# DMA lane placement in the first-chunk prologue of a hand-scheduled Mamba scan and Hadamard FFN kernel

A Trainium2 kernel in Tile, reviewed for correctness before it was run.

## The reference

~~~python
import numpy as np
import jax
import jax.numpy as jnp
def _softmax(x, axis=-1):
    return jax.nn.softmax(x, axis=axis)
def _gelu(x):
    return jax.nn.gelu(x, approximate=True)
def _silu(x):
    return jax.nn.silu(x)
def _sigmoid(x):
    return jax.nn.sigmoid(x)
def _layernorm(x, axis=-1, eps=1e-05):
    m = jnp.mean(x, axis=axis, keepdims=True)
    v = jnp.var(x, axis=axis, keepdims=True)
    return (x - m) / jnp.sqrt(v + eps)
def _scatter_add(tgt, idx, src, axis=0):
    return tgt.at[idx].add(src)
def _segment_sum(src, seg, n):
    return jax.ops.segment_sum(src, seg, n)
kernel_name = 'mk_seq_preln_d1_jaxref_r8_28c167'
def setup_inputs(seed: int=0):
    np.random.seed(seed)
    _w = jnp.asarray
    def _L0_attn_setup():
        import jax, jax.numpy as jnp
        import numpy as np
        D_MODEL = 256
        D_INNER = 256
        D_XB = 64
        D_STATE = 32
        DT_RANK = 128
        D_FF = 704
        BATCH = 2
        SEQ = 128
        EPS = 1e-05
        def _rmsnorm(x, w):
            var = jnp.mean(jnp.square(x), axis=-1, keepdims=True)
            return x * jax.lax.rsqrt(var + EPS) * w
        def _selective_scan(x, dt, A, B, C):
            b, l, g, p = x.shape
            n = A.shape[-1]
            def step(h, inp):
                x_t, dt_t, B_t, C_t = inp
                dA = jnp.exp(dt_t[..., None] * A)
                h = dA * h + (dt_t * x_t)[..., None] * B_t[:, :, None, :]
                y = jnp.einsum('bgpn,bgn->bgp', h, C_t)
                return (h, y)
            h0 = jnp.zeros((b, g, p, n), x.dtype)
            xs = tuple((jnp.moveaxis(a, 1, 0) for a in (x, dt, B, C)))
            _, ys = jax.lax.scan(step, h0, xs)
            return jnp.moveaxis(ys, 0, 1)
        def _mamba(u, in_proj_w, dt_proj_w, dt_proj_b, A_log, D_param, out_proj_w):
            b, l, _ = u.shape
            zxbcdt = u @ in_proj_w.T
            splits = np.cumsum([D_INNER, D_XB, D_XB, D_INNER]).tolist()
            z, x, Bc, Cc, dt_raw = jnp.split(zxbcdt, splits, axis=-1)
            dt = jax.nn.softplus(dt_raw @ dt_proj_w.T + dt_proj_b)
            g = D_INNER // D_STATE
            g_kv = D_XB // D_STATE
            rep = g // g_kv
            x = jnp.repeat(x.reshape(b, l, g_kv, D_STATE), rep, axis=2)
            Bm = jnp.repeat(Bc.reshape(b, l, g_kv, D_STATE), rep, axis=2)
            Cm = Cc.reshape(b, l, g, D_STATE)
            A = -jnp.exp(A_log).reshape(g, D_STATE, D_STATE)
            dt = dt.reshape(b, l, g, D_STATE)
            y = _selective_scan(x, dt, A, Bm, Cm).reshape(b, l, D_INNER)
            y = y + x.reshape(b, l, D_INNER) * D_param
            y = y * jax.nn.silu(z)
            return y @ out_proj_w.T
        def _forward(hidden_states, in_proj_w, dt_proj_w, dt_proj_b, A_log, D_param, out_proj_w, gate_w, up_w, down_w, norm1_w, norm2_w):
            h = hidden_states + _mamba(_rmsnorm(hidden_states, norm1_w), in_proj_w, dt_proj_w, dt_proj_b, A_log, D_param, out_proj_w)
            xn = _rmsnorm(h, norm2_w)
            mlp = jax.nn.silu(xn @ gate_w.T) * (xn @ up_w.T) @ down_w.T
            return h + mlp
        key = jax.random.key(seed)
        ks = jax.random.split(key, 8)
        s = lambda k, shape, scale=0.02: jax.random.normal(k, shape, jnp.float32) * scale
        proj_dim = 2 * D_INNER + 2 * D_XB + DT_RANK
        return {'hidden_states': jax.random.normal(ks[0], (BATCH, SEQ, D_MODEL), jnp.float32), 'in_proj_w': s(ks[1], (proj_dim, D_MODEL)), 'dt_proj_w': s(ks[2], (D_INNER, DT_RANK)), 'dt_proj_b': jnp.full((D_INNER,), -4.6, jnp.float32), 'A_log': jnp.log(jnp.tile(jnp.arange(1, D_STATE + 1, dtype=jnp.float32), (D_INNER, 1))), 'D_param': jnp.ones((D_INNER,), jnp.float32), 'out_proj_w': s(ks[3], (D_MODEL, D_INNER)), 'gate_w': s(ks[4], (D_FF, D_MODEL)), 'up_w': s(ks[5], (D_FF, D_MODEL)), 'down_w': s(ks[6], (D_MODEL, D_FF)), 'norm1_w': jnp.ones((D_MODEL,), jnp.float32), 'norm2_w': jnp.ones((D_MODEL,), jnp.float32)}
    _L0_attn_in = _L0_attn_setup()
    def _L0_ffn_setup():
        import jax, jax.numpy as jnp
        import numpy as np
        B, S, D, H = (4, 256, 256, 1024)
        def fwht(x):
            orig_shape = x.shape
            n = orig_shape[-1]
            x = x.reshape(-1, n)
            h = 1
            while h < n:
                xb = x.reshape(-1, n // (2 * h), 2, h)
                a = xb[:, :, 0, :]
                b = xb[:, :, 1, :]
                x = jnp.stack([a + b, a - b], axis=2).reshape(-1, n)
                h *= 2
            scale = jnp.asarray(1.0 / np.sqrt(n), dtype=x.dtype)
            return (x * scale).reshape(orig_shape)
        key = jax.random.key(seed)
        kx, k1, k2, k3 = jax.random.split(key, 4)
        x = jax.random.normal(kx, (B, S, D), dtype=jnp.float32)
        W1 = jax.random.normal(k1, (H, D), dtype=jnp.float32) * (1.0 / np.sqrt(D))
        W2 = jax.random.normal(k2, (D, H), dtype=jnp.float32) * (1.0 / np.sqrt(H))
        W3 = jax.random.normal(k3, (H, D), dtype=jnp.float32) * (1.0 / np.sqrt(D))
        return {'x': x, 'W1': W1, 'W2': W2, 'W3': W3}
    _L0_ffn_in = _L0_ffn_setup()
    _d = {'L0_attn_hidden_states': _L0_attn_in['hidden_states'], 'L0_attn_in_proj_w': _L0_attn_in['in_proj_w'], 'L0_attn_dt_proj_w': _L0_attn_in['dt_proj_w'], 'L0_attn_dt_proj_b': _L0_attn_in['dt_proj_b'], 'L0_attn_A_log': _L0_attn_in['A_log'], 'L0_attn_D_param': _L0_attn_in['D_param'], 'L0_attn_out_proj_w': _L0_attn_in['out_proj_w'], 'L0_attn_gate_w': _L0_attn_in['gate_w'], 'L0_attn_up_w': _L0_attn_in['up_w'], 'L0_attn_down_w': _L0_attn_in['down_w'], 'L0_attn_norm1_w': _L0_attn_in['norm1_w'], 'L0_attn_norm2_w': _L0_attn_in['norm2_w'], 'L0_ffn_W1': _L0_ffn_in['W1'], 'L0_ffn_W2': _L0_ffn_in['W2'], 'L0_ffn_W3': _L0_ffn_in['W3']}
    _x0 = _d['L0_attn_hidden_states']
    _d['L0_attn_hidden_states'] = jax.random.normal(jax.random.fold_in(jax.random.key(seed), 1), (4, 1024, 256), dtype=_x0.dtype)
    del _x0
    return _d
def reference(L0_attn_hidden_states, L0_attn_in_proj_w, L0_attn_dt_proj_w, L0_attn_dt_proj_b, L0_attn_A_log, L0_attn_D_param, L0_attn_out_proj_w, L0_attn_gate_w, L0_attn_up_w, L0_attn_down_w, L0_attn_norm1_w, L0_attn_norm2_w, L0_ffn_W1, L0_ffn_W2, L0_ffn_W3):
    def _L0_attn_ref(hidden_states, in_proj_w, dt_proj_w, dt_proj_b, A_log, D_param, out_proj_w, gate_w, up_w, down_w, norm1_w, norm2_w):
        import jax, jax.numpy as jnp
        import numpy as np
        D_MODEL = 256
        D_INNER = 256
        D_XB = 64
        D_STATE = 32
        DT_RANK = 128
        D_FF = 704
        BATCH = 2
        SEQ = 128
        EPS = 1e-05
        def _rmsnorm(x, w):
            var = jnp.mean(jnp.square(x), axis=-1, keepdims=True)
            return x * jax.lax.rsqrt(var + EPS) * w
        def _selective_scan(x, dt, A, B, C):
            b, l, g, p = x.shape
            n = A.shape[-1]
            def step(h, inp):
                x_t, dt_t, B_t, C_t = inp
                dA = jnp.exp(dt_t[..., None] * A)
                h = dA * h + (dt_t * x_t)[..., None] * B_t[:, :, None, :]
                y = jnp.einsum('bgpn,bgn->bgp', h, C_t)
                return (h, y)
            h0 = jnp.zeros((b, g, p, n), x.dtype)
            xs = tuple((jnp.moveaxis(a, 1, 0) for a in (x, dt, B, C)))
            _, ys = jax.lax.scan(step, h0, xs)
            return jnp.moveaxis(ys, 0, 1)
        def _mamba(u, in_proj_w, dt_proj_w, dt_proj_b, A_log, D_param, out_proj_w):
            b, l, _ = u.shape
            zxbcdt = u @ in_proj_w.T
            splits = np.cumsum([D_INNER, D_XB, D_XB, D_INNER]).tolist()
            z, x, Bc, Cc, dt_raw = jnp.split(zxbcdt, splits, axis=-1)
            dt = jax.nn.softplus(dt_raw @ dt_proj_w.T + dt_proj_b)
            g = D_INNER // D_STATE
            g_kv = D_XB // D_STATE
            rep = g // g_kv
            x = jnp.repeat(x.reshape(b, l, g_kv, D_STATE), rep, axis=2)
            Bm = jnp.repeat(Bc.reshape(b, l, g_kv, D_STATE), rep, axis=2)
            Cm = Cc.reshape(b, l, g, D_STATE)
            A = -jnp.exp(A_log).reshape(g, D_STATE, D_STATE)
            dt = dt.reshape(b, l, g, D_STATE)
            y = _selective_scan(x, dt, A, Bm, Cm).reshape(b, l, D_INNER)
            y = y + x.reshape(b, l, D_INNER) * D_param
            y = y * jax.nn.silu(z)
            return y @ out_proj_w.T
        def _forward(hidden_states, in_proj_w, dt_proj_w, dt_proj_b, A_log, D_param, out_proj_w, gate_w, up_w, down_w, norm1_w, norm2_w):
            h = hidden_states + _mamba(_rmsnorm(hidden_states, norm1_w), in_proj_w, dt_proj_w, dt_proj_b, A_log, D_param, out_proj_w)
            xn = _rmsnorm(h, norm2_w)
            mlp = jax.nn.silu(xn @ gate_w.T) * (xn @ up_w.T) @ down_w.T
            return h + mlp
        return _forward(hidden_states, in_proj_w, dt_proj_w, dt_proj_b, A_log, D_param, out_proj_w, gate_w, up_w, down_w, norm1_w, norm2_w)
    def _L0_ffn_ref(x, W1, W2, W3):
        import jax, jax.numpy as jnp
        import numpy as np
        B, S, D, H = (4, 256, 256, 1024)
        def fwht(x):
            orig_shape = x.shape
            n = orig_shape[-1]
            x = x.reshape(-1, n)
            h = 1
            while h < n:
                xb = x.reshape(-1, n // (2 * h), 2, h)
                a = xb[:, :, 0, :]
                b = xb[:, :, 1, :]
                x = jnp.stack([a + b, a - b], axis=2).reshape(-1, n)
                h *= 2
            scale = jnp.asarray(1.0 / np.sqrt(n), dtype=x.dtype)
            return (x * scale).reshape(orig_shape)
        up_gate = jnp.einsum('bsd,hd->bsh', x, W1)
        up_lin = jnp.einsum('bsd,hd->bsh', x, W3)
        hidden = jax.nn.silu(up_gate) * up_lin
        hidden = fwht(hidden)
        out = jnp.einsum('bsh,dh->bsd', hidden, W2)
        return out
    x = L0_attn_hidden_states
    x = x + _L0_attn_ref(_layernorm(x, axis=-1), L0_attn_in_proj_w, L0_attn_dt_proj_w, L0_attn_dt_proj_b, L0_attn_A_log, L0_attn_D_param, L0_attn_out_proj_w, L0_attn_gate_w, L0_attn_up_w, L0_attn_down_w, L0_attn_norm1_w, L0_attn_norm2_w)
    x = x + _L0_ffn_ref(_layernorm(x, axis=-1), L0_ffn_W1, L0_ffn_W2, L0_ffn_W3)
    return x
_drawn_inputs = setup_inputs
def setup_inputs(seed=0):
    import zlib
    import numpy as np
    out = dict(_drawn_inputs(seed))
    spreads = {'L0_attn_dt_proj_b': (-4.599999904632568, 0.6),
     'L0_attn_D_param': (1.0, 0.6),
     'L0_attn_norm1_w': (1.0, 0.6),
     'L0_attn_norm2_w': (1.0, 0.6)}
    factors = {'L0_attn_in_proj_w': 5.19,
     'L0_attn_dt_proj_w': 8.0,
     'L0_attn_A_log': 8.0,
     'L0_attn_out_proj_w': 4.884,
     'L0_attn_gate_w': 21.813,
     'L0_attn_up_w': 19.537,
     'L0_attn_down_w': 19.649,
     'L0_ffn_W1': 8.0,
     'L0_ffn_W2': 8.0,
     'L0_ffn_W3': 8.0}
    for name, (base, spread) in spreads.items():
        noise = np.random.default_rng([zlib.crc32(name.encode()), seed]).standard_normal(out[name].shape)
        drawn = base * np.exp(spread * noise) if base else spread * noise
        out[name] = jnp.asarray(drawn.astype(out[name].dtype))
    for name, factor in factors.items():
        out[name] = (out[name] * factor).astype(out[name].dtype)
    return out
~~~

## The kernel before

This version produced NaN or inf:

~~~text
NonfiniteError: cd_215 has 65536 nan elements, 100%
~~~

~~~python
from collections import defaultdict
from contextlib import ExitStack
from functools import partial
import concourse.bass as bass
import concourse.tile as tile
from concourse import mybir
from concourse._compat import with_exitstack
F32 = mybir.dt.float32
AF = mybir.ActivationFunctionType
ALU = mybir.AluOpType
PSUM = bass.MemoryType.PSUM
DRAM = bass.MemoryType.DRAM
P = 128
BATCH, SEQ, DM = 4, 1024, 256
DFF = 704
HID = 1024
T = 512
TT = T // P
EPS = 1e-5
CZ, CXB, CC, CDT = 0, 256, 384, 640
@with_exitstack
def tile_block(ctx: ExitStack, tc: tile.TileContext, a, out):
    nc = tc.nc
    wp = ctx.enter_context(tc.tile_pool(name="w", bufs=1))
    p1 = ctx.enter_context(tc.tile_pool(name="p1", bufs=1))
    p2 = ctx.enter_context(tc.tile_pool(name="p2", bufs=2))
    p3 = ctx.enter_context(tc.tile_pool(name="p3", bufs=3))
    pda = ctx.enter_context(tc.tile_pool(name="pda", bufs=4))
    sm = ctx.enter_context(tc.tile_pool(name="sm", bufs=4))
    dr = ctx.enter_context(tc.tile_pool(name="dr", bufs=2, space=DRAM))
    ps_b = ctx.enter_context(tc.tile_pool(name="ps_b", bufs=1, space=PSUM))
    ps_x = ctx.enter_context(tc.tile_pool(name="ps_x", bufs=1, space=PSUM))
    ps_y = ctx.enter_context(tc.tile_pool(name="ps_y", bufs=1, space=PSUM))
    ps_m = ctx.enter_context(tc.tile_pool(name="ps_m", bufs=4, space=PSUM))
    ctx.enter_context(tc.manual_schedule())
    def dense_psum():
        return ps_m.tile([P, T], F32, tag="dense", name="dense")
    def load(name, shape, src, dtype=F32):
        t = wp.tile(shape, dtype, tag=name, name=name)
        nc.sync.dma_start(out=t, in_=src)
        return t
    def load_x(u):
        u["x"] = p3.tile([P, TT, DM], F32, tag="x", name="x")
        b, c = u["b"], u["c"]
        nc.sync.dma_start(
            out=u["x"], in_=a["x"][b, c * T : (c + 1) * T, :].rearrange("(t p) d -> p t d", p=P)
        )
    us = [{"b": b, "c": c} for b in range(BATCH) for c in range(SEQ // T)]
    load_x(us[0])
    ident = load("ident", [P, P], a["ident"])
    n1 = load("n1", [P, 2], a["n1"])
    win = load("win", [P, 2, 768], a["win"].rearrange("(k p) f -> p k f", p=P))
    dtw = load("dtw", [P, DM], a["dtw"])
    dtb = load("dtb", [P, 2], a["dtb"])
    nega = load("nega", [P, 64], a["alog"])
    n2 = load("n2", [P, 2], a["n2"])
    dpar = load("dpar", [P, 2], a["dpar"])
    rsel = load("rsel", [P, 8, 32], a["rsel"])
    mhalf = wp.tile([P, TT], F32, tag="mhalf", name="mhalf")
    nc.vector.memset(mhalf, -0.5)
    w2h = wp.tile([P, 8, DM], F32, tag="w2h", name="w2h")
    W = {}
    def load_weights():
        W["wo"] = load("wo", [P, 2, DM], a["wo"].rearrange("(k p) f -> p k f", p=P))
        W["wg"] = load("wg", [P, 2, DFF], a["wg"].rearrange("(k p) f -> p k f", p=P))
        W["wu"] = load("wu", [P, 2, DFF], a["wu"].rearrange("(k p) f -> p k f", p=P))
        wd = W["wd"] = wp.tile([P, 6, DM], F32, tag="wd", name="wd")
        nc.sync.dma_start(
            out=wd[:, 0:5, :], in_=a["wd"][0:640, :].rearrange("(k p) f -> p k f", p=P)
        )
        nc.sync.dma_start(out=wd[0:64, 5, :], in_=a["wd"][640:DFF, :])
        W["had"] = load("had", [P, P], a["had"])
        big = W["big"] = p1.tile([P, 8, T], F32, tag="big", name="w2big")
        nc.sync.dma_start(out=big[:, :, 0:DM], in_=a["w2"].rearrange("(k p) f -> p k f", p=P))
    def load_weights2():
        W["w1"] = load("w1", [P, 2, HID], a["w1"].rearrange("(k p) f -> p k f", p=P))
        W["w3"] = load("w3", [P, 2, HID], a["w3"].rearrange("(k p) f -> p k f", p=P))
    load_x(us[1])
    def scale_win():
        for k in range(2):
            nc.vector.tensor_scalar(win[:, k, :], win[:, k, :], n1[:, k : k + 1], None, ALU.mult)
    def scale_weights():
        wo, wg, wu, wd = (W[n] for n in ("wo", "wg", "wu", "wd"))
        nc.vector.tensor_scalar(wo, wo, 0.5, None, ALU.mult)
        for k in range(2):
            nc.vector.tensor_scalar(wg[:, k, :], wg[:, k, :], n2[:, k : k + 1], None, ALU.mult)
            nc.vector.tensor_scalar(wu[:, k, :], wu[:, k, :], n2[:, k : k + 1], None, ALU.mult)
        nc.vector.tensor_scalar(wd[:, 0:5, :], wd[:, 0:5, :], 0.5, None, ALU.mult)
        nc.vector.tensor_scalar(wd[0:64, 5, :], wd[0:64, 5, :], 0.5, None, ALU.mult)
    def hadamard(step):
        big = W["big"]
        src, dst = big[:, :, 0:DM], big[:, :, DM:T]
        if step % 2:
            src, dst = dst, src
        h = 1 << step
        for lo in range(8):
            if lo & h:
                continue
            nc.gpsimd.tensor_tensor(dst[:, lo, :], src[:, lo, :], src[:, lo + h, :], ALU.add)
            nc.gpsimd.tensor_tensor(dst[:, lo + h, :], src[:, lo, :], src[:, lo + h, :], ALU.subtract)
    def hadamard_end(k):
        pw = dense_psum().rearrange("p (k d) -> p k d", k=2)
        for j in range(2):
            nc.tensor.matmul(
                pw[:, j, :], lhsT=W["had"], rhs=W["big"][:, k + j, DM:T], start=True, stop=True
            )
        nc.scalar.mul(w2h[:, k : k + 2, :], pw, 1.0 / 64.0)
    def row_stats(u, src, ts, centred=True):
        if 0 in ts:
            u["mv"] = sm.tile([P, 2, TT], F32, tag="mv", name="mv")
        for t in ts:
            junk = p1.tile([P, DM], F32, tag="junk", name="junk")
            nm, ms = u["mv"][:, 0, t : t + 1], u["mv"][:, 1, t : t + 1]
            if centred:
                nc.scalar.activation(
                    junk, src[:, t, :], AF.Identity, scale=-1.0 / (16 * DM), accum_out=nm
                )
            nc.scalar.activation(
                junk,
                src[:, t, :],
                AF.Square,
                bias=nm if centred else 0.0,
                scale=1.0 / 16,
                accum_out=ms,
            )
    def rsqrt_eps(dst, var):
        nc.gpsimd.tensor_scalar(dst, var, EPS, 1.0, ALU.add, ALU.mult)
        nc.gpsimd.tensor_tensor(dst, dst, mhalf, ALU.pow)
    def scaled_rows(dst, src, scale, bias, ts):
        for t in ts:
            nc.scalar.activation(
                dst[:, t, :],
                src[:, t, :],
                AF.Identity,
                bias=bias[:, t : t + 1] if bias is not None else 0.0,
                scale=scale[:, t : t + 1],
            )
    def transposes(u, src):
        u["pt"] = [dense_psum() for _ in range(2)]
        for k in range(2):
            for t in range(TT):
                nc.tensor.transpose(
                    u["pt"][k][:, t * P : (t + 1) * P], src[:, t, k * P : (k + 1) * P], ident
                )
    def transposed(u, name):
        u[name] = p3.tile([P, 2, T], F32, tag="T", name=name)
        for k in range(2):
            nc.scalar.copy(u[name][:, k, :], u["pt"][k])
    def project(w, col, n, src):
        dst = dense_psum()
        for k in range(2):
            nc.tensor.matmul(
                dst[:n],
                lhsT=w[:, k, col : col + n],
                rhs=src[:, k, :],
                start=(k == 0),
                stop=(k == 1),
            )
        return dst
    todo = defaultdict(lambda: defaultdict(list))
    def at(tick, lane, fn, *args):
        todo[tick][lane].append(partial(fn, *args))
    def run(tick, lane):
        for fn in todo[tick].pop(lane, ()):
            fn()
    def gated(tick, u, dst, wa, wb, col, n, src):
        g = {}
        def pe():
            g["pg"] = project(W[wa], col, n, u[src])
            g["pu"] = project(W[wb], col, n, u[src])
        def act():
            g["th"] = p2.tile([P, T], F32, tag="th", name="th")
            g["up"] = p2.tile([P, T], F32, tag="up", name="up")
            nc.scalar.activation(g["th"][:n], g["pg"][:n], AF.Tanh, scale=0.5)
            nc.scalar.copy(g["up"][:n], g["pu"][:n])
        def dve():
            nc.vector.scalar_tensor_tensor(
                g["th"][:n], g["th"][:n], 1.0, g["pg"][:n], ALU.add, ALU.mult
            )
        def pool():
            nc.gpsimd.tensor_tensor(u[dst[0]][:n, dst[1], :], g["th"][:n], g["up"][:n], ALU.mult)
        at(tick, "PE", pe)
        at(tick + 1, "ACT", act)
        at(tick + 1, "DVE", dve)
        at(tick + 1 + tick % 2, "POOL", pool)
    def add_rows(tick, u, lhs, rhs, per_tick, lane="PE"):
        po = {}
        def pe(t):
            if t % 2 == 0:
                po[t // 2] = dense_psum().rearrange("p (t d) -> p t d", t=2)
            left, right = lhs(), rhs()
            n = len(left)
            for k in range(n):
                nc.tensor.matmul(
                    po[t // 2][:, t % 2, :],
                    lhsT=left[k][:, t * P : (t + 1) * P],
                    rhs=right[k],
                    start=(k == 0),
                    stop=(k == n - 1),
                )
        def add(i):
            hr = u["hr"][:, 2 * i : 2 * i + 2, :]
            nc.vector.tensor_tensor(hr, hr, po[i], ALU.add)
        for t in range(TT):
            at(tick + t // per_tick, lane, pe, t)
            if t % 2:
                at(tick + t // per_tick + 1, "DVE", add, t // 2)
    def pre(u, H):
        s = {}
        def small():
            s["small"] = t = sm.tile([P, 5, TT], F32, tag="s", name="s")
            r1, q, var = t[:, 0, :], t[:, 2, :], u["mv"][:, 1, :]
            rsqrt_eps(r1, var)
            nc.gpsimd.tensor_tensor(q, var, r1, ALU.mult)
            nc.gpsimd.tensor_tensor(q, q, r1, ALU.mult)
            rsqrt_eps(q, q)
        def small_end():
            r1, nm1, q, rr, nmr = (s["small"][:, i, :] for i in range(5))
            nm16 = u["mv"][:, 0, :]
            nc.gpsimd.tensor_tensor(rr, r1, q, ALU.mult)
            nc.gpsimd.tensor_tensor(nmr, nm16, rr, ALU.mult)
            nc.gpsimd.tensor_scalar(nmr, nmr, 16.0, None, ALU.mult)
            nc.gpsimd.tensor_tensor(nm1, nm16, r1, ALU.mult)
            nc.gpsimd.tensor_scalar(nm1, nm1, 16.0, None, ALU.mult)
            u["r1"], u["nm1"], s["rr"], s["nmr"] = r1, nm1, rr, nmr
        def un(ts):
            if 0 in ts:
                s["un"] = p1.tile([P, TT, DM], F32, tag="tok", name="un")
            scaled_rows(s["un"], u["x"], s["rr"], s["nmr"], ts)
        def pe_x():
            s["px"] = project(win, CXB, P, u["ut"])
            s["pr"] = project(win, CDT, P, u["ut"])
        def act_x():
            s["xb"] = p2.tile([P, T], F32, tag="tmp", name="xb")
            nc.scalar.copy(s["xb"], s["px"])
            s["raw"] = p2.tile([P, T], F32, tag="tmp", name="raw")
            nc.scalar.copy(s["raw"], s["pr"])
        def dma_xb():
            u["xbd"] = dr.tile([P, T], F32, tag="xbd", name="xbd")
            nc.sync.dma_start(out=u["xbd"], in_=s["xb"])
        def dma_xr(kv):
            if kv == 0:
                u["xr"] = p2.tile([P, 2, T], F32, tag="xr", name="xr")
            for b in range(4):
                rows = u["xbd"][32 * kv + 8 * b : 32 * kv + 8 * b + 8, :]
                nc.sync.dma_start(
                    out=u["xr"][32 * b : 32 * b + 32, kv, :],
                    in_=rows.unsqueeze(0).broadcast_to([4, 8, T]),
                )
        def pe_dt():
            s["pv"] = [dense_psum() for _ in range(2)]
            for h in range(2):
                nc.tensor.matmul(
                    s["pv"][h], lhsT=dtw[:, h * P : (h + 1) * P], rhs=s["raw"], start=True, stop=True
                )
        def act_v(hs):
            if 0 in hs:
                for n in ("e", "vp", "dt"):
                    s[n] = [p2.tile([P, T], F32, tag=n, name=n) for _ in range(2)]
                u["dtd"] = dr.tile([2, 32, 4, T], F32, tag="dtd", name="dtd")
                u["ud"] = dr.tile([2, 32, 4, T], F32, tag="ud", name="ud")
            for h in hs:
                bias = dtb[:, h : h + 1]
                nc.scalar.activation(s["e"][h], s["pv"][h], AF.Abs, bias=bias)
                nc.scalar.activation(s["vp"][h], s["pv"][h], AF.Relu, bias=bias)
        def act_e(hs):
            for h in hs:
                nc.scalar.activation(s["e"][h], s["e"][h], AF.Exp, scale=-1.0)
        def act_ln(hs):
            for h in hs:
                nc.scalar.activation(s["dt"][h], s["e"][h], AF.Ln, bias=1.0)
        def dve_w(h):
            s["w1m"] = p1.tile([P, T], F32, tag="w1m", name="w1m")
            nc.vector.tensor_scalar(s["w1m"], s["e"][h], 1.0, -1.0, ALU.add, ALU.add)
        def minus_w(h, eng):
            eng.tensor_tensor(s["e"][h], s["e"][h], s["w1m"], ALU.subtract)
        def plus_e(h, eng):
            eng.tensor_tensor(s["dt"][h], s["dt"][h], s["e"][h], ALU.add)
        def make_dt(h, eng):
            dt = s["dt"][h]
            eng.tensor_tensor(dt, dt, s["vp"][h], ALU.add)
        def dma_dt(h):
            nc.sync.dma_start(out=u["dtd"][h].rearrange("m b t -> b m t"), in_=s["dt"][h])
        def make_u(h, eng):
            eng.tensor_tensor(s["e"][h], s["dt"][h], u["xr"][:, h, :], ALU.mult)
        def dma_u(h):
            nc.sync.dma_start(out=u["ud"][h].rearrange("m b t -> b m t"), in_=s["e"][h])
        def pe_c(h):
            s["pc"] = project(win, CC + h * P, P, u["ut"])
        def act_c(h):
            if h == 0:
                u["cd"] = dr.tile([2, P, T], F32, tag="cd", name="cd")
            s["cc"] = p2.tile([P, T], F32, tag="tmp", name="cc")
            nc.scalar.copy(s["cc"], s["pc"])
        def dma_c(h):
            nc.sync.dma_start(out=u["cd"][h], in_=s["cc"])
        def pe_z(h):
            s["pz"] = project(win, CZ + h * P, P, u["ut"])
        def act_z(h):
            if h == 0:
                u["zs"] = p2.tile([P, 2, T], F32, tag="zs", name="zs")
            nc.scalar.activation(u["zs"][:, h, :], s["pz"], AF.Tanh, scale=0.5)
        def dve_z(h):
            zs = u["zs"][:, h, :]
            nc.vector.scalar_tensor_tensor(zs, zs, 1.0, s["pz"], ALU.add, ALU.mult)
        if H == 0:
            at(-45, "ACT", row_stats, u, u["x"], range(TT))
            at(-39, "POOL", small)
            at(-37, "POOL", small_end)
            at(-32, "ACT", un, range(TT))
            at(-30, "PE", lambda: transposes(u, s["un"]))
            at(-30, "ACTend", transposed, u, "ut")
            at(-24, "PE", pe_x)
            at(-23, "ACT", act_x)
            at(-23, "SP", dma_xb)
            at(-22, "SP", dma_xr, 0)
            at(-16, "PE", pe_dt)
            at(-16, "PE", pe_c, 0)
            at(-15, "PE", pe_z, 0)
            at(-15, "ACT", act_v, (0,))
            at(-15, "ACT", act_e, (0,))
            at(-15, "ACT", act_ln, (0,))
            at(-14, "DVE", dve_w, 0)
            for fn in (minus_w, plus_e, make_dt, make_u):
                at(-13, "DVE", fn, 0, nc.vector)
            at(-13, "SP", dma_dt, 0)
            at(-13, "SP", dma_u, 0)
            at(-12, "ACT", act_c, 0)
            at(-12, "ACT", act_v, (1,))
            at(-12, "ACT", act_z, 0)
            at(-11, "DVE", dve_z, 0)
            at(-3, "SPend", dma_c, 0)
            at(0, "ACT", act_e, (1,))
            at(0, "ACT", act_ln, (1,))
            at(0, "SP", dma_xr, 1)
        else:
            if H > 32:
                at(H - 54, "SP", load_x, u)
            at(H - 45, "ACTend", lambda: row_stats(u, u["x"], (0, 1)))
            at(H - 43, "ACTend", lambda: row_stats(u, u["x"], (2, 3)))
            at(H - 39, "POOL", small)
            at(H - 37, "POOL", small_end)
            at(H - 32, "ACT", un, (0, 1))
            at(H - 31, "ACT", un, (2, 3))
            at(H - 30, "PE", lambda: transposes(u, s["un"]))
            at(H - 30, "ACTend", transposed, u, "ut")
            at(H - 24, "PE", pe_x)
            at(H - 23, "ACT", act_x)
            at(H - 22, "SP", dma_xb)
            at(H - 20, "SP", dma_xr, 0)
            at(H - 19, "SP", dma_xr, 1)
            at(H - 16, "PE", pe_dt)
            at(H - 16, "PE", pe_c, 0)
            at(H - 15, "PE", pe_z, 0)
            at(H - 15, "ACT", act_v, (0, 1))
            at(H - 14, "ACT", act_c, 0)
            at(H - 14, "ACT", act_e, (0, 1))
            at(H - 14, "ACT", act_z, 0)
            at(H - 13, "ACTend", act_ln, (0, 1))
            at(H - 13, "DVE", dve_w, 0)
            at(H - 13, "DVE", dve_z, 0)
            at(H - 13, "POOL", minus_w, 0, nc.gpsimd)
            at(H - 12, "SP", dma_c, 0)
            at(H - 11, "POOL", plus_e, 0, nc.gpsimd)
            at(H - 11, "POOL", make_dt, 0, nc.gpsimd)
            at(H - 9, "SP", dma_dt, 0)
            at(H - 9, "POOL", make_u, 0, nc.gpsimd)
            at(H - 7, "SP", dma_u, 0)
        at(H - 10, "PE", pe_c, 1)
        at(H - 9, "ACT", act_c, 1)
        at(H - 9, "PE", pe_z, 1)
        at(H - 8, "ACT", act_z, 1)
        at(H - 8, "DVE", dve_z, 1)
        at(H - 1, "SPend", dma_c, 1)
        at(H + 4, "DVE", dve_w, 1)
        at(H + 5, "POOL", minus_w, 1, nc.gpsimd)
        at(H + 5, "POOL", plus_e, 1, nc.gpsimd)
        at(H + 5, "POOL", make_dt, 1, nc.gpsimd)
        at(H + 7, "SP", dma_dt, 1)
        at(H + 7, "POOL", make_u, 1, nc.gpsimd)
        at(H + 9, "SP", dma_u, 1)
    def post(u, E):
        s = {}
        def hr(ts):
            if 0 in ts:
                u["hr"] = p2.tile([P, TT, DM], F32, tag="hr", name="hr")
            scaled_rows(u["hr"], u["x"], u["r1"], u["nm1"], ts)
        def small2():
            t = sm.tile([P, 2, TT], F32, tag="s2", name="s2")
            r3 = t[:, 1, :]
            rsqrt_eps(r3, u["mv"][:, 1, :])
            s["r3"] = r3
        def small3():
            t = sm.tile([P, 2, TT], F32, tag="s2", name="s2")
            nm, r4 = t[:, 0, :], t[:, 1, :]
            nm16, var = u["mv"][:, 0, :], u["mv"][:, 1, :]
            rsqrt_eps(r4, var)
            nc.gpsimd.tensor_tensor(nm, nm16, r4, ALU.mult)
            nc.gpsimd.tensor_scalar(nm, nm, 16.0, None, ALU.mult)
            s["r4"], s["nm"] = r4, nm
        def hn(scale, bias):
            s["tok"] = p1.tile([P, TT, DM], F32, tag="tok", name="hn")
            scaled_rows(s["tok"], u["hr"], s[scale], s[bias] if bias else None, range(TT))
        def big(name):
            u[name] = p1.tile([P, 8, T], F32, tag="big", name=name)
        def store():
            b, c = u["b"], u["c"]
            nc.sync.dma_start(
                out=out[b, c * T : (c + 1) * T, :].rearrange("(t p) d -> p t d", p=P), in_=u["hr"]
            )
        at(E + 3, "ACT", hr, (0, 1))
        at(E + 4, "ACT", hr, (2, 3))
        add_rows(
            E + 3,
            u,
            lambda: [u["yt"][:, k, :] for k in range(2)],
            lambda: [W["wo"][:, k, :] for k in range(2)],
            4,
            "PEend",
        )
        at(E + 5, "ACTend", lambda: row_stats(u, u["hr"], (0, 1), False))
        at(E + 6, "ACTend", lambda: row_stats(u, u["hr"], (2, 3), False))
        at(E + 7, "POOL", small2)
        at(E + 8, "ACT", hn, "r3", None)
        at(E + 9, "PE", lambda: transposes(u, s["tok"]))
        at(E + 9, "ACTend", transposed, u, "ht")
        at(E + 9, "POOL", lambda: nc.gpsimd.tensor_tensor(u["hr"], u["hr"], u["x"], ALU.add))
        at(E + 10, "PE", big, "m")
        sizes = [min(P, DFF - c * P) for c in range(6)]
        for c, n in enumerate(sizes):
            gated(E + 10 + c, u, ("m", c), "wg", "wu", c * P, n, "ht")
        add_rows(
            E + 18,
            u,
            lambda: [u["m"][:n, c, :] for c, n in enumerate(sizes)],
            lambda: [W["wd"][:n, c, :] for c, n in enumerate(sizes)],
            1,
        )
        at(E + 20, "ACTend", lambda: row_stats(u, u["hr"], (0, 1)))
        at(E + 22, "ACTend", lambda: row_stats(u, u["hr"], (2, 3)))
        at(E + 23, "POOL", small3)
        at(E + 24, "ACT", hn, "r4", "nm")
        at(E + 25, "PE", lambda: transposes(u, s["tok"]))
        at(E + 25, "ACTend", transposed, u, "xt")
        at(E + 26, "PE", big, "g")
        for c in range(8):
            gated(E + 26 + c, u, ("g", c), "w1", "w3", c * P, P, "xt")
        add_rows(
            E + 36,
            u,
            lambda: [u["g"][:, c, :] for c in range(8)],
            lambda: [w2h[:, c, :] for c in range(8)],
            1,
        )
        at(E + 41, "SP", store)
    an = nega.rearrange("p (h j b a) -> p h j b a", h=2, j=4, b=4)
    NQ = 16 * len(us)
    qs = [
        {"u": us[q // 16], "h": q // 8 % 2, "j": q // 2 % 4, "g": q % 2, "n": q % 16}
        for q in range(NQ)
    ]
    def spread(s, dst, src):
        m = 8 * s["j"] + 4 * s["g"]
        rows = s["u"][src][s["h"], m : m + 4].rearrange("q b t -> q (b t)")
        nc.sync.dma_start(
            out=dst.rearrange("p b t -> p (b t)"),
            in_=rows.unsqueeze(0).broadcast_to([32, 4, 4 * T]),
        )
    def dma_da(q):
        s = qs[q]
        s["da"] = pda.tile([P, 4, T], F32, tag="da", name="da")
        spread(s, s["da"], "dtd")
    def dma_ub(q):
        s = qs[q]
        s["ub"] = p2.tile([P, 4, T], F32, tag="ub", name="ub")
        spread(s, s["ub"], "ud")
        if s["n"] % 8 == 0:
            u, h = s["u"], s["h"]
            u["br"] = p2.tile([P, T], F32, tag="br", name="br")
            nc.sync.dma_start(
                out=u["br"],
                in_=u["xbd"][64 + 32 * h : 96 + 32 * h, :].unsqueeze(1).broadcast_to([32, 4, T]),
            )
    def dma_cr(q):
        s = qs[q]
        if s["g"]:
            s["cr"] = qs[q - 1]["cr"]
            return
        s["cr"] = p2.tile([P, T], F32, tag="cr", name="cr")
        src = s["u"]["cd"][s["h"], 32 * s["j"] : 32 * s["j"] + 32, :]
        nc.sync.dma_start(out=s["cr"], in_=src.unsqueeze(1).broadcast_to([32, 4, T]))
    def exp(q, b):
        s = qs[q]
        da = s["da"][:, b, :]
        nc.scalar.activation(
            da, da, AF.Exp, scale=an[:, s["h"], s["j"], b, s["g"] : s["g"] + 1]
        )
    def carry_of(s):
        return s["u"]["carry"][:, s["h"], s["j"], :, s["g"]]
    def times_b(q, b0):
        s = qs[q]
        u = s["u"]
        first = s["n"] % 8 == 0 and b0 == 0
        if first:
            u["pb"] = ps_b.tile([P, T], F32, tag="b", name="pb")
            nc.scalar.copy(u["pb"], u["br"])
        s["bx"] = ps_x.tile([P, 2, T], F32, tag="bx", name="bx")
        by = u["br"] if first else u["pb"]
        nc.vector.tensor_tensor(
            s["bx"], s["ub"][:, b0 : b0 + 2, :], by.unsqueeze(1).broadcast_to([P, 2, T]), ALU.mult
        )
    def scan(q, b):
        s = qs[q]
        u = s["u"]
        da = s["da"][:, b, :]
        start = 0.0 if u["c"] == 0 else carry_of(s)[:, b : b + 1]
        nc.vector.tensor_tensor_scan(da, da, s["bx"][:, b % 2, :], start, ALU.mult, ALU.add)
    def times_c(q):
        s = qs[q]
        u = s["u"]
        if u["c"] == 0:
            if s["n"] == 0:
                kept = p2.tile([P, 2, 4, 4, 2], F32, tag="carry", name="carry")
                u["carry"] = us[us.index(u) + 1]["carry"] = kept
            nc.gpsimd.tensor_copy(carry_of(s), s["da"][:, :, T - 1])
        nc.gpsimd.tensor_tensor(
            s["da"], s["da"], s["cr"].unsqueeze(1).broadcast_to([P, 4, T]), ALU.mult
        )
    def sum_states(q):
        s = qs[q]
        u = s["u"]
        first, last = s["n"] % 8 == 0, s["n"] % 8 == 7
        if first:
            u["py"] = ps_y.tile([P, T], F32, tag="y", name="py")
        for b in range(4):
            nc.tensor.matmul(
                u["py"][32 * b : 32 * b + 32, :],
                lhsT=rsel[:, 2 * s["j"] + s["g"], :],
                rhs=s["da"][:, b, :],
                start=first,
                stop=last,
            )
        if last:
            at(2 * q + 4, "DVE", y_dx, u, s["h"])
            at(2 * q + 5, "POOL0", y_z, u, s["h"])
    def y_dx(u, h):
        if h == 0:
            u["yt"] = p3.tile([P, 2, T], F32, tag="T", name="yt")
        nc.vector.scalar_tensor_tensor(
            u["yt"][:, h, :], u["xr"][:, h, :], dpar[:, h : h + 1], u["py"], ALU.mult, ALU.add
        )
    def y_z(u, h):
        nc.gpsimd.tensor_tensor(u["yt"][:, h, :], u["yt"][:, h, :], u["zs"][:, h, :], ALU.mult)
    for k, u in enumerate(us):
        pre(u, 32 * k)
        post(u, 32 * k + 32)
    def weights_ready():
        nc.scalar.activation(nega, nega, AF.Exp)
        nc.vector.tensor_scalar(nega, nega, -1.0, None, ALU.mult)
    at(-31, "ACT", weights_ready)
    at(-34, "DVE", scale_win)
    at(1, "SPend", load_weights)
    at(15, "SPend", load_weights2)
    at(16, "DVE", scale_weights)
    for i in range(3):
        at(11 + 2 * i, "POOL", hadamard, i)
    for i in range(4):
        at(18 + i, "PE", hadamard_end, 2 * i)
    def has(q):
        return 0 <= q < NQ
    tick = min(todo)
    while todo:
        q, half = divmod(tick, 2)
        run(tick, "PE")
        run(tick, "ACT")
        if has(q + 1):
            for b in (2 * half, 2 * half + 1):
                exp(q + 1, b)
        if has(q):
            times_b(q, 2 * half)
            scan(q, 2 * half)
        run(tick, "DVE")
        if has(q):
            scan(q, 2 * half + 1)
        run(tick, "POOL0")
        if half == 0 and has(q - 1):
            times_c(q - 1)
        run(tick, "POOL")
        if half == 1 and has(q - 1):
            sum_states(q - 1)
        run(tick, "PEend")
        run(tick, "ACTend")
        run(tick, "SP")
        if half == 1:
            if has(q + 2):
                dma_ub(q + 2)
            if has(q + 3):
                dma_da(q + 3)
            if has(q + 2):
                dma_cr(q + 2)
        run(tick, "SPend")
        assert not todo[tick], (tick, list(todo[tick]))
        del todo[tick]
        tick += 1
def _laid_out(i):
    import numpy as np
    b, j, r = np.meshgrid(np.arange(4), np.arange(4), np.arange(8), indexing="ij")
    half = (32 * j + 8 * b + r).reshape(-1)
    order = np.concatenate([half, P + half])
    def cols(v):
        return v.reshape(2, P).T
    rsel = np.zeros((32, 4, 8, 32), np.float32)
    for m in range(8):
        for q in range(4):
            rsel[:, q, m, 4 * m + q] = 1.0
    had = np.ones((1, 1), np.float32)
    while had.shape[0] < P:
        had = np.block([[had, had], [had, -had]])
    w = {k.split("_", 2)[2]: v for k, v in i.items()}
    win = w["in_proj_w"].T
    laid = {
        "x": w["hidden_states"],
        "win": np.concatenate([win[:, order], win[:, 256:]], axis=1),
        "dtw": w["dt_proj_w"].T[:, order],
        "dtb": cols(w["dt_proj_b"][order]),
        "alog": w["A_log"].reshape(64, 4, 32).transpose(2, 1, 0).reshape(P, 64),
        "dpar": cols(w["D_param"][order]),
        "wo": w["out_proj_w"].T[order],
        "wg": w["gate_w"].T,
        "wu": w["up_w"].T,
        "wd": w["down_w"].T,
        "n1": cols(w["norm1_w"]),
        "n2": cols(w["norm2_w"]),
        "w1": w["W1"].T,
        "w2": w["W2"].T,
        "w3": w["W3"].T,
        "ident": np.eye(P, dtype=np.float32),
        "rsel": rsel.reshape(P, 8, 32),
        "had": had.astype(np.float32),
    }
    return {k: np.ascontiguousarray(v) for k, v in laid.items()}
def kernel(**inputs):
    import concourse.bacc as bacc
    import numpy as np
    from concourse.bass_utils import run_bass_kernel_spmd
    laid = _laid_out({k: np.asarray(v) for k, v in inputs.items()})
    nc = bacc.Bacc("TRN2", target_bir_lowering=False, num_devices=1)
    aps = {
        k: nc.dram_tensor(f"in_{k}", v.shape, mybir.dt.from_np(v.dtype), kind="ExternalInput").ap()
        for k, v in laid.items()
    }
    out = nc.dram_tensor("out_0", (BATCH, SEQ, DM), F32, kind="ExternalOutput").ap()
    with tile.TileContext(nc) as tc:
        tile_block(tc, aps, out)
    r = run_bass_kernel_spmd(nc, [{f"in_{k}": v for k, v in laid.items()}], core_ids=[0])
    return r.results[0]["out_0"]
~~~

## The change

The kernel runs one fused layer (layernorm, Mamba block with MLP, layernorm, gated FFN with a Hadamard transform) over eight chunks of 512 tokens. A table of ticks and lanes fixes the program order on every engine. The change issues the first chunk's store of the C projection to its DRAM tile from the `SP` lane of tick -3 instead of `SPend`. It now precedes the broadcast load `dma_cr(0)` of the same tick, so that load finds written data.

~~~diff
--- before.py
+++ after.py
@@ -328,9 +328,9 @@
             at(-12, "ACT", act_c, 0)
             at(-12, "ACT", act_v, (1,))
             at(-12, "ACT", act_z, 0)
             at(-11, "DVE", dve_z, 0)
-            at(-3, "SPend", dma_c, 0)
+            at(-3, "SP", dma_c, 0)
             at(0, "ACT", act_e, (1,))
             at(0, "ACT", act_ln, (1,))
             at(0, "SP", dma_xr, 1)
         else:
~~~

## The check

The check is the build for the chip, then a run in the instruction-level simulator with its race detector on. The run must end, and the outputs must be finite and agree with the reference within bounds. The ways it can end:

A. it passes
B. a data race: two accesses to the same memory (SBUF, PSUM or DRAM) that nothing orders, a PSUM bank conflict among them
C. a semaphore race: a wait that different increments can meet, or an increment or clear that is not ordered with a wait and can change what the wait sees
D. deadlock or hang: instructions wait on each other for ever, whether the build finds the cycle, the simulator stops, or the run times out
E. NaN or inf turns up in an output or on the way
F. wrong values: finite, but they differ from the reference by more than the check allows
G. a read of memory that was never written or still holds another tile's data, or an access out of bounds
H. the build refuses the kernel: no space, an operand or instruction that the hardware rules do not allow, or a check of the builder such as low-precision accumulation
I. the chip stops the program with an error

## The review, before the run

**The changed order.** Tick -3 gives `q, half = -2, 1`, so `dma_ub(0)`, `dma_da(1)` and `dma_cr(0)` are issued between `run(tick, "SP")` and `run(tick, "SPend")`. In the old order `dma_cr(0)` read `cd` before its first write. A [32, 4, 512] broadcast read is 65536 elements, which matches the old error. With the store in `SP`, the write of `cd[0]` precedes the read and Tile orders the pair. That NaN is gone.

**Which tile the store reads.** `dma_c` takes `in_=s["cc"]` when it is called. For H = 0, `act_c(0)` runs at -12 and `act_c(1)` at -9, and each rebinds `s["cc"]`. At -3 `dma_c(0)` therefore stores the C rows of half 1 into `cd[0]`, and at -1 `dma_c(1)` stores the same tile into `cd[1]`. Half 0 of chunk 0 uses the wrong C. This is finite but wrong. Later chunks store at H-12, before H-9, and are sound here.

**Softplus order for H >= 32 (least trusted).** The scheme is dt = relu(v) + ln(1+e) + (e - w), with e = exp(-|v|) and w = (1+e) - 1. `minus_w` overwrites `s["e"][h]` in place, so `act_ln` must come first.

At tick H-13 the code has `at(H - 13, "POOL", minus_w, 0, nc.gpsimd)` and `at(H - 13, "ACTend", act_ln, (0, 1))`. The loop calls `run(tick, "POOL")` before `run(tick, "ACTend")`. Tile tracks dependencies in program order, so `act_ln` for half 0 faithfully reads the residue d = e - w. The ordering is race-free and numerically wrong.

With fp32 rounding, as the Trainium skill's "VectorE: DVE Perf Modes" states for DVE compute, |d| is at most 2^-24, about 6e-8, with either sign. Where v < 0, `vp` is 0 and dt = ln(1+d) + d, which is negative for roughly half of those elements.

`A_log` is scaled by 8, so A = -n^8, reaching -1.1e12 at n = 32. `exp` then evaluates exp(dt * A), about exp(+5e4) at dt = -5e-8. This overflows to inf, and states from about n = 16 up can overflow. The scan computes `da * h + bx`, so inf spreads, and a following da of 0 gives NaN. Chunk 1 (q = 16 onward) reaches this during the run, before any comparison of outputs. Chunk 0 avoids it: `act_ln (0,)` is at -15 and `minus_w` at -13. Half 1 is also safe, since `minus_w` runs at H+5.

**Checked and found safe.**
- `dtd` and `ud`: half 0 is stored by H-9 and H-7, and first read at H-5 and H-3. Half 1 is stored at H+7 and H+9, and read at H+11 and H+13.
- `cd[1]`: stored at H-1, read at H+13.
- `da` with 4 slots: a tile is loaded at 2q-5 and last read at 2q+3. Its successor loads later in that same tick, in program order.
- `ub` and `cr` with 2 slots: the old reader always precedes the reuse.
- `tmp` with 2 slots: `cc0` has no reader and frees after its write. `cc1` frees after both stores, before chunk 1's `raw` at tick 9. The move adds no slot cycle.
- Tag `T` with 3 slots: each fourth allocation follows the oldest tile's last read.
- PSUM: 1 + 2 + 1 + 4 = 8 banks. The `py` groups use separate 32-partition quadrants, and `y_dx` at H+18 precedes the next start at H+19.
- `yt`: `y_z` in `POOL0` at H+35 precedes `PEend` of that tick.
- Hadamard: three steps end in `DM:T`, which `hadamard_end` reads. The scale 1/64 includes the 0.5 for the tanh form.
- Partial tiles: `wd`, `m`, `th` and `up` are read only over the `n` rows written.

**Remaining doubt.** If the residue rounded to exactly zero everywhere, dt would be 0 rather than negative. The result would then be finite and wrong.

A 2%, B 2%, C 1%, D 2%, E 70%, F 20%, G 2%, H 1%, I 0%.

Forecast: E

## The result

The version produced NaN or inf.

~~~text
NonfiniteError: dt.float32@da_792_set:[[2048, 128], [1, 512]]_acted has 12740 nonfinite elements, 19.439697265625%
~~~

## The repair

A later version passed the same check. Against the failing version:

~~~diff
--- before.py
+++ after.py
@@ -290,10 +290,10 @@
         def act_c(h):
             if h == 0:
                 u["cd"] = dr.tile([2, P, T], F32, tag="cd", name="cd")
-            s["cc"] = p2.tile([P, T], F32, tag="tmp", name="cc")
-            nc.scalar.copy(s["cc"], s["pc"])
+            s["cc", h] = p2.tile([P, T], F32, tag="tmp", name="cc")
+            nc.scalar.copy(s["cc", h], s["pc"])
         def dma_c(h):
-            nc.sync.dma_start(out=u["cd"][h], in_=s["cc"])
+            nc.sync.dma_start(out=u["cd"][h], in_=s["cc", h])
         def pe_z(h):
             s["pz"] = project(win, CZ + h * P, P, u["ut"])
         def act_z(h):
@@ -356,7 +356,7 @@
             at(H - 14, "ACT", act_c, 0)
             at(H - 14, "ACT", act_e, (0, 1))
             at(H - 14, "ACT", act_z, 0)
-            at(H - 13, "ACTend", act_ln, (0, 1))
+            at(H - 13, "ACT", act_ln, (0, 1))
             at(H - 13, "DVE", dve_w, 0)
             at(H - 13, "DVE", dve_z, 0)
             at(H - 13, "POOL", minus_w, 0, nc.gpsimd)
~~~

## Which parts matter

Each of these was run through the same check:

- only the part of the repair at lines 293 to 296 (from `s["cc"] = p2.tile([P, T], F32, tag="tmp", name="cc")`) of the failing version: produced NaN or inf, as before
- only the part of the repair at lines 359 to 359 (from `at(H - 13, "ACTend", act_ln, (0, 1))`) of the failing version: gave wrong values ("output 0 (4, 1024, 256): relative error 3.754e-01 (under 2e-2 is asked for); farthest at (0, 109, 119): -2984.02587890625 for 3884.69091796875")

## Why

**The fault.** For every chunk after the first, the softplus steps of half 0 run in the wrong order. The kernel builds dt as relu(v) + ln(1+e) + (e - w), with e = exp(-|v|) and w = (1+e) - 1. `minus_w` overwrites `s["e"][h]` in place, so `act_ln` must read it first. Two lines of the `H >= 32` branch share a tick:

`at(H - 13, "ACTend", act_ln, (0, 1))`
`at(H - 13, "POOL", minus_w, 0, nc.gpsimd)`

The main loop calls `run(tick, "POOL")` before `run(tick, "ACTend")`. The subtraction therefore stands earlier in program order, and Tile orders the logarithm after it. `act_ln` reads the rounding residue d = e - w instead of e. Nothing races.

**The arithmetic.** For e between 0 and 1, rounding 1+e leaves |d| at most 2^-24, about 6e-8, of either sign. Where v < 0, `vp` is 0 and dt = ln(1+d) + d. A negative d gives a negative dt, down to about -1.2e-7.

`A_log` is multiplied by 8, so `nega` holds -n^8 for n = 1 to 32. `exp` evaluates exp(dt * A), which is now exp of a positive number. fp32 overflows above about 88.7. At dt = -1.2e-7 that happens from n = 13 (13^8 is about 8.2e8), and at n = 32 a dt of -1e-10 suffices.

**The message.** It names an `_acted` write of a `da` tile, 128 rows of 512, which is the shape of `da = s["da"][:, b, :]` in `exp`. 12740 of 65536 elements is 19.44%. A fraction of that size fits up to about half the tokens over the upper states. The check stopped at the output of `exp`, before any scan had to spread the value.

Half 1 escapes, because its `minus_w` runs at `H + 5`. Chunk 0 escapes in half 0, because `act_ln` is at -15 and `minus_w` at -13.

**The second fault.** `dma_c` reads `s["cc"]` when it is called. For H = 0, `act_c` runs at -12 for half 0 and at -9 for half 1, and each call rebinds the same key. The stores at -3 and -1 then both send the half 1 tile, so `cd[0]` holds the wrong C for chunk 0.

**The repair.** Line 359 moves `act_ln` to the `ACT` lane. That lane runs before `DVE` and `POOL` of the same tick, so the logarithm sees e intact. This line alone removes the non-finite values. It is a cure of that fault and not a silencing, since it restores the order that the formula needs.

Lines 293 to 296 key the tile by half. Alone they leave the NaN or inf in place, so they have nothing to do with the reported failure. They are still needed. With line 359 alone the output is wrong by 3.754e-01, farthest at (0, 109, 119), a token of chunk 0.

The change under review, `SPend` to `SP`, is kept in the passing version. The earlier `cd_215` message did not return. The change caused neither fault: both stand in the version before it too, whose run stopped at `cd_215`.

**Not settled.** The message does not say whether the elements are inf or NaN, and it does not print which chunk `da_792` belongs to. By the code, `qs[16]` is the first entry whose `exp` can use the bad dt.

## On a chip

The order is fixed in the program and Tile's waits enforce it, so by the code a chip would also take the logarithm of the residue and compute wrong results from chunk 1 on; the stale `s["cc"]` binding would spoil chunk 0 there as well. Whether it would show inf is not shown: the Trainium skill's "ScalarE: Activation LUTs" says out-of-range inputs are clamped by per-function settings and gives no measured value for a large finite input to exp. No chip run is shown.

## The review in hindsight

The review was right. The deciding step was to set the two entries of tick H-13 against the loop's lane order: "The loop calls `run(tick, "POOL")` before `run(tick, "ACTend")`." It then followed the residue through `A_log` scaled by 8 to an overflow in `exp`, which made E likelier than F.

It also found the stale `s["cc"]` binding and called it finite but wrong, which the run of line 359 alone confirms.

One small flaw is in the size estimate. It used dt of about -5e-8 and "from about n = 16 up", but dt is the sum of ln(1+d) and d, so it reaches about -1.2e-7 and overflow begins near n = 13. This does not alter the forecast.

## What to carry to other kernels

In a kernel scheduled by tick and lane, check two entries of one tick against the order in which the loop runs the lanes, above all when one of them overwrites its input in place. Tile's ordering then preserves the wrong order faithfully, and a race detector has nothing to object to. Where a deferred call reads a shared dictionary key, list every rebinding between the intended write and the call. After a fix that removes one NaN, read the remaining schedule afresh, since the next fault may have been hidden behind it.
